# A change to a kernel

A Trainium2 kernel in raw Bass. Each change is traced through the code before it is run; then its result is given, and at the end why.

## The inputs

From the reference program:

~~~python
kernel_name = 'mk_vit_tower_postln_d2_tok_img1024_r4_d89858'
~~~

The reference program's inputs, by name, type and shape:

~~~text
x: float32 [16, 96, 96, 3]
L0_tok_W_proj: float32 [256, 768]
L0_tok_b_proj: float32 [256]
L0_tok_pos_emb: float32 [36, 256]
L0_attn_Wk: float32 [256, 256]
L0_attn_Wq: float32 [256, 256]
L0_attn_Wv: float32 [256, 256]
L0_attn_Wu: float32 [256, 256]
L0_attn_kln_w: float32 [16]
L0_attn_kln_b: float32 [16]
L0_attn_qln_w: float32 [16]
L0_attn_qln_b: float32 [16]
L0_ffn_cn_w1: float32 [256, 256]
L0_ffn_cn_b1: float32 [256]
L0_ffn_cn_w2: float32 [256, 128]
L0_ffn_cn_b2: float32 [128]
L0_ffn_cn_w3: float32 [128, 64]
L0_ffn_cn_b3: float32 [64]
L0_ffn_cn_w4: float32 [64, 1]
L0_ffn_cn_b4: float32 [1]
L0_ffn_gc_w1: float32 [256, 128]
L0_ffn_gc_b1: float32 [128]
L0_ffn_gc_w2: float32 [128, 64]
L0_ffn_gc_b2: float32 [64]
L0_ffn_gc_w3: float32 [64, 1]
L0_ffn_gc_b3: float32 [1]
L0_ffn_adaptive_range: float32 [1]
L1_attn_Wq: float32 [256, 256]
L1_attn_bq: float32 [256]
L1_attn_Wk: float32 [256, 256]
L1_attn_bk: float32 [256]
L1_attn_Wv: float32 [256, 256]
L1_attn_bv: float32 [256]
L1_attn_Wo: float32 [256, 256]
L1_attn_bo: float32 [256]
L1_ffn_Wr: float32 [256, 64]
L1_ffn_br: float32 [64]
L1_ffn_Wup: float32 [64, 256, 64]
L1_ffn_bup: float32 [64, 64]
L1_ffn_Wgate: float32 [64, 256, 64]
L1_ffn_bgate: float32 [64, 64]
L1_ffn_Wdown: float32 [64, 64, 256]
L1_ffn_bdown: float32 [64, 256]
~~~

## The kernel

This version passes the check below. Parts that the changes do not touch are left out, as marked.

~~~python
from contextlib import ExitStack
import numpy as np
import concourse.bass as bass
from concourse import mybir
F32 = mybir.dt.float32
F32R = mybir.dt.float32r
ALU = mybir.AluOpType
ACT = mybir.ActivationFunctionType
AX = mybir.AxisListType
P = 128
B, SEQ, E = 16, 36, 256
NT = B * SEQ
HALF = NT // 2
EC = E // P
KD = 768 // P
HEADS, HD = 16, 16
HPC = P // HD
QP = 64
PAIRS = B // 2
TRI = 3
NTRI = 6
TT, TTN = 96, 6
NX, XH = 64, 64
XP = NX // 2
GROUP = 64
NG = NT // GROUP
NGH = (NG + 1) // 2
BUDGET = NG * 16
EPS = 1e-5
NEG = -1e30
CYCLES = 3
WU = 2 * XP
WS = 4
HS = 4
HEAD = 1
LAG = 2
AHEAD = 3
TURN = {"scores": 6, "shift": 40, "sums": 48, "groups": 51, "selected": 65, "counts": 74, "total": 98}
FB = 3
FP = 2
CST = {}
def _constants():
    parts = []
    at = 0
    def put(name, a):
        nonlocal at
        full = np.zeros((P, a.shape[1]), np.float32)
        full[:a.shape[0]] = a
        CST[name] = (at, a.shape[1])
        parts.append(full)
        at += a.shape[1]
    p = np.arange(P)
    same_head = (p[:, None] // HD == p[None, :] // HD).astype(np.float32)
    put("ident", np.eye(P, dtype=np.float32))
    put("center", np.eye(P, dtype=np.float32) - same_head / HD)
    put("head_mean", same_head / HD)
    put("all_mean", np.full((P, P), 1.0 / E, np.float32))
    put("ones", np.ones((P, P), np.float32))
    put("same_half", (p[:, None] // NX == p[None, :] // NX).astype(np.float32))
    put("same_expert", (p[:, None] % NX == p[None, :] % NX).astype(np.float32))
    put("to_both", (p[:, None] == p[None, :] % NX).astype(np.float32))
    put("to_second", ((p[:, None] + NX) == p[None, :]).astype(np.float32))
    h = np.arange(E) // HD
    put("v_mask", (h[None, :] % TRI == (np.arange(TRI * SEQ) // SEQ)[:, None]).astype(np.float32))
    q = p % QP
# ... lines 66 to 71 left out
    half = HD // 2
# ... lines 73 to 77 left out
    return np.concatenate(parts, axis=1)
CONST = _constants()
PAR = ["kln_w", "kln_b", "qln_w", "qln_b", "b_proj", "b_proj1", "cn_b1", "cn_b11", "cn_b2", "cn_b3", "cn_b4",
       "gc_b1", "gc_b2", "gc_b3", "ar", "bq", "bq1", "bk", "bk1", "bv", "bv1", "bo", "bo1"]
PCOL = {n: i for i, n in enumerate(PAR)}
NPAR = len(PAR)
SHUFFLE = [p - 8 if p % 16 >= 8 else p + 8 for p in range(32)]
def build(nc, d, out):
    ctx = ExitStack()
    with ctx:
        def sb(name, shape, dt=F32):
            return ctx.enter_context(nc.sbuf_tensor(name, shape, dt))
        def sem(name):
            return ctx.enter_context(nc.semaphore(name))
        ps = ctx.enter_context(nc.psum_tensor("ps", [P, 8, 512], F32))
        big_at = -(-nc.sbuf_base // 32) * 32
        big = sb("big", [P, EC * HPC * NT])
        tmp = sb("tmp", [P, 4224])
# ... lines 96 to 100 left out
        wa1 = wa0
# ... lines 102 to 111 left out
        ha = sb("ha", [P, EC, NT])
        hb = sb("hb", [P, EC, NT])
        res = sb("res", [P, EC, NT])
        xc = sb("xc", [P, EC, NT])
        qt = sb("qt", [P, EC, NT + QP])
        kc = res
        def part(area, at, *shape, rows=P):
            n = int(np.prod(shape))
            flat = area[0:rows, at:at + n]
            if len(shape) == 1:
                return flat
            axes = "abcd"[:len(shape)]
            return flat.rearrange(f"p ({' '.join(axes)}) -> p {' '.join(axes)}",
                                  **{x: k for x, k in zip(axes[1:], shape[1:])})
# ... lines 126 to 128 left out
        kb = part(big, 0, EC, HPC, NT)
        sq = part(tmp, 0, EC, NT)
        sd = part(tmp, EC * NT, EC, NT)
        rs = part(tmp, 2 * EC * NT, EC, NT)
        scal = sb("scal", [P, 2, HPC])
        xr = sb("xr", [P, 2, EC, TRI * SEQ])
        vm = part(tmp, 0, 2, 2, E, rows=TRI * SEQ)
        ssb = part(tmp, 1024, 2, HEADS, SEQ)
# ... lines 137 to 142 left out
        cx = sb("cx", [P, EC, NT])
# ... lines 144 to 154 left out
        nk = NG - 1
# ... lines 156 to 184 left out
        cnt = sb("cnt", [P, 2 * nk])
        base = sb("base", [P, nk])
        fs_dram = nc.dram_tensor("fs_dram", (NX, NT), F32, kind="Internal").ap()
# ... lines 188 to 193 left out
        before = xc[:].rearrange("p c n -> p (c n)")[:, 0:2 * NT - NX]
# ... lines 195 to 203 left out
        def C(name, rows=P):
            a, n = CST[name]
            return cst[0:rows, a:a + n]
        def par_col(name, rows=P):
            return par[0:rows, PCOL[name]:PCOL[name] + 1]
        ident = C("ident")
# ... lines 210 to 225 left out
        s_kraw = sem("s_kraw")
        s_qraw = sem("s_qraw")
        s_kcopy = sem("s_kcopy")
        s_sq_k = sem("s_sq_k")
        s_sq_q = sem("s_sq_q")
        s_kvar = sem("s_kvar")
        s_qvar = sem("s_qvar")
        s_sd_k = sem("s_sd_k")
        s_sd_q = sem("s_sd_q")
        s_qk_ready = sem("s_qk_ready")
        s_xr_ready = sem("s_xr_ready")
        s_fs_stored = sem("s_fs_stored")
        s_s_psum = sem("s_s_psum")
# ... lines 239 to 255 left out
        s_x_ready = sem("s_x_ready")
# ... lines 257 to 273 left out
        s_qb_ready = sem("s_qb_ready")
# ... lines 275 to 311 left out
        s_dve_n = sem("s_dve_n")
        s_act_n = sem("s_act_n")
# ... lines 314 to 317 left out
        def hs_(half):
            return slice(half * HALF, (half + 1) * HALF)
        def split(ap):
            return ap.rearrange("p (b t) -> p b t", t=SEQ)
# ... lines 322 to 365 left out
        def layer_in(layer):
            return ha if layer == 0 else hb
        def pass_io(cy):
            return [(hb, res), (res, xc), (xc, res)][cy]
        @block.tensor
        def _(pe):
            def proj(w, x, bank, half_first=True):
                for half in range(2):
                    for c in range(EC):
                        for k in range(EC):
                            ins = pe.matmul(ps[:, bank + 2 * c + half, 0:HALF], w[:, k, c * P:(c + 1) * P],
                                            x[:, k, hs_(half)], start=(k == 0), stop=(k == EC - 1))
                return ins
# ... lines 379 to 394 left out
            def norm_stats(n):
                for half in range(2):
                    pe.wait_ge(s_r_ready, 2 * n + half + 1)
                    for c in range(EC):
                        ins = pe.matmul(ps[:, 4 + half, 0:HALF], C("all_mean"), res[:, c, hs_(half)],
                                        start=(c == 0), stop=(c == EC - 1))
                    ins.then_inc(s_mean_psum, 1)
                for half in range(2):
                    pe.wait_ge(s_sqn_ready, 2 * n + half + 1)
                    for c in range(EC):
                        ins = pe.matmul(ps[:, 6 + half, 0:HALF], C("all_mean"), sq[:, c, hs_(half)],
                                        start=(c == 0), stop=(c == EC - 1))
                    ins.then_inc(s_var_psum, 1)
            def attention(layer):
                x = layer_in(layer)
                w = wa0 if layer == 0 else wa1
                if layer == 0:
                    pe.wait_ge(s_w_ready, 2)
                    pe.wait_ge(s_h0_ready, 4)
                    proj(wkc[:, 0], x, 0).then_inc(s_kraw, 1)
                    proj(wkc[:, 1], x, 4).then_inc(s_qraw, 1)
                    for m, (psum, squares) in enumerate(((s_kvar, s_sq_k), (s_qvar, s_sq_q))):
                        pe.wait_ge(squares, 1)
                        pe.wait_ge(s_kcopy, m + 1)
                        buf = sq if m == 0 else sd
                        for half in range(2):
                            for c in range(EC):
                                ins = pe.matmul(ps[:, 4 * m + 2 * c + half, 0:HALF], C("head_mean"),
                                                buf[:, c, hs_(half)], start=True, stop=True)
                        ins.then_inc(psum, 1)
                else:
                    pe.wait_ge(s_ld_a1, 16)
                    pe.wait_ge(s_x_ready, 4)
                    proj(wa1[:, 1], x, 0).then_inc(s_kraw, 1)
                    proj(wa1[:, 0], x, 4).then_inc(s_qraw, 1)
                pe.wait_ge(s_ld_a0v, 16)
                def scores(n, i):
                    if i >= 2:
                        pe.wait_ge(s_s_read if layer == 0 else s_sub_ready, n - 1)
                    for j in range(2):
                        b = 2 * i + j
                        for c in range(EC):
                            ins = pe.matmul(ps[QP * j:QP * j + QP, 2 * (i % 2) + c, 0:HPC * SEQ],
                                            qt[:, c, b * SEQ:b * SEQ + QP], kb[:, c, :, b * SEQ:(b + 1) * SEQ],
                                            start=True, stop=True)
                    ins.then_inc(s_s_psum, 1)
                def values(n, i):
                    if n:
                        pe.wait_ge(s_vm_ready, n)
                    for j in range(2):
                        pe.wait_ge(s_xr_ready, 2 * n + j + 1)
                        for k in range(EC):
                            ins = pe.matmul(ps[0:TRI * SEQ, 6, j * E:(j + 1) * E], xr[:, j, k, :], w[:, 2, k, :],
                                            start=(k == 0), stop=(k == EC - 1))
                    ins.then_inc(s_v_psum, 1)
# ... lines 450 to 463 left out
                def weigh(n):
                    pe.wait_ge(s_turned, n + layer + 1)
                    pe.wait_ge(s_vm_ready, n + 1)
                    if n:
                        pe.wait_ge(s_o_ready, n)
                    for j in range(2):
                        for t in range(NTRI):
                            a, b_ = TRI * HD * t, min(TRI * HD * (t + 1), E)
                            ins = pe.matmul(ps[QP * j:QP * j + QP, 7, a:b_], pt[:, n % 2, t, QP * j:QP * j + QP],
                                            vm[:, n % 2, j, a:b_], start=True, stop=True)
                    ins.then_inc(s_o_psum, 1)
                n0 = PAIRS * layer
                pe.wait_ge(s_qk_ready, layer + 1)
                for i in range(PAIRS + 2):
                    if i < PAIRS:
                        scores(n0 + i, i)
                    if i >= 1:
                        turn(i - 1)
                    if i < PAIRS:
                        values(n0 + i, i)
                    if 1 <= i <= PAIRS:
                        weigh(n0 + i - 1)
                pe.wait_ge(s_turned, (PAIRS + 1) * (layer + 1))
                proj(w[:, 3], cx, 0).then_inc(s_u_psum, 1)
            attention(0)
            norm_stats(0)
# ... lines 490 to 494 left out
            pe.wait_ge(s_g1r, 1)
            pe.matmul(ps[0:64, 3, 336:336 + B], gw2, gg1[:], start=True, stop=True).then_inc(s_g2p, 1)
            pe.wait_ge(s_g2r, 1)
            pe.matmul(ps[:, 3, 352:352 + B], gw3, gg2[:], start=True, stop=True).then_inc(s_g3p, 1)
            pe.wait_ge(s_ld_cn, 16)
            pe.wait_ge(s_g3r, 1)
# ... lines 501 to 527 left out
            norm_stats(1)
            attention(1)
            norm_stats(2)
            both = C("to_both", NX)
            def route(step):
                if step == "scores":
                    pe.wait_ge(s_sc_ready, 1)
                    for i in range(TTN // 2):
                        ins = pe.transpose(ps[:, 3, i * TT:(i + 1) * TT],
                                           sc[:, i, :, :].rearrange("p h e -> p (h e)"), ident[0:TT, 0:TT])
                    ins.then_inc(s_tr_psum, 1)
                elif step == "shift":
                    pe.wait_ge(s_srt_ready, 1)
                    pe.matmul(ps[0:NX, 2, 0:HALF], ident[:, NX:P], srt[:], start=True, stop=True).then_inc(s_sh_psum, 1)
                elif step == "sums":
                    pe.wait_ge(s_st_ready, 1)
                    pe.matmul(ps[:, 1, 0:2 * NG], both, st[:], start=True, stop=True).then_inc(s_st_psum, 1)
                elif step == "groups":
                    pe.wait_ge(s_dg_ready, 1)
                    for j, bank in enumerate((0, 2)):
                        pe.matmul(ps[:, bank, 0:HALF], C("ones", NX),
                                  dg[:].rearrange("p g e -> p (g e)")[:, hs_(j)], start=True, stop=True)\
                          .then_inc(s_g_psum, 1)
                elif step == "selected":
                    pe.wait_ge(s_d_ready, 2)
                    pe.matmul(ps[:, 1, 0:NG], C("same_expert"), sel[:], start=True, stop=True).then_inc(s_d_psum, 1)
                elif step == "counts":
                    pe.wait_ge(s_cnt_ready, nk)
                    pe.matmul(ps[:, 2, 0:nk], C("same_expert"), cnt[:, 0:nk], start=True, stop=False)
                    pe.matmul(ps[:, 2, 0:nk], C("to_second"), cnt[:, nk:2 * nk], start=False, stop=True)\
                      .then_inc(s_cnt_psum, 1)
                elif step == "total":
                    pe.wait_ge(s_mk_ready, 1)
                    pe.matmul(ps[:, 3, 0:HALF], C("same_half"), msc[:], start=True, stop=True).then_inc(s_sum_psum, 1)
            pe.wait_ge(s_ld_wr, 32)
            pe.wait_ge(s_x_ready, 6)
            for i in range(TTN):
                for k in range(EC):
# ... lines 566 to 617 left out
        def _(act):
            act.wait_ge(s_ld_par, 16)
            act.wait_ge(s_ld_cst, 16)
            act.memzero(qt[:, :, NT:NT + QP]).then_inc(s_act_n, 1)
            for m in range(2):
                act.wait_ge(s_w_psum, m + 1)
                act.activation(wkc[:, m].rearrange("p c n -> p (c n)"), ps[:, 4 + m, :], ACT.Copy)\
                   .then_inc(s_w_ready, 1)
            def bank4(first, half=None):
                return ps[:, first:first + 4, 0:HALF].rearrange("p (c h) n -> p c h n", c=EC)
            def halves(x):
                return x[:, :, 0:NT].rearrange("p c (h n) -> p c h n", h=2)
            def norm(n):
                for half in range(2):
                    act.wait_ge(s_xc_ready, 2 * n + half + 1)
                    act.activation(sq[:, :, hs_(half)], xc[:, :, hs_(half)], ACT.Square).then_inc(s_sqn_ready, 1)
                for half in range(2):
                    act.wait_ge(s_var_psum, 2 * n + half + 1)
                    act.activation(sd[:, 0, hs_(half)], ps[:, 6 + half, 0:HALF], ACT.Sqrt, bias=C("eps"))\
                       .then_inc(s_sdn_ready, 1)
            def attention(layer):
                if layer == 0:
                    act.wait_ge(s_kcopy, 1)
                    act.activation(sq, kc[:], ACT.Square).then_inc(s_sq_k, 1)
                    act.wait_ge(s_kcopy, 2)
                    act.activation(sd, cx[:], ACT.Square).then_inc(s_sq_q, 1)
                    for m, (psum, done, buf) in enumerate(((s_kvar, s_sd_k, sq), (s_qvar, s_sd_q, sd))):
                        act.wait_ge(psum, 1)
                        for c in range(EC):
                            ins = act.activation(halves(buf)[:, c], bank4(4 * m)[:, c], ACT.Sqrt, bias=C("eps"))
                        ins.then_inc(done, 1)
                else:
                    for m, (psum, bias, buf) in enumerate(((s_kraw, "bk", kc), (s_qraw, "bq", cx))):
                        act.wait_ge(psum, 2)
                        for c in range(EC):
                            ins = act.activation(halves(buf)[:, c], bank4(4 * m)[:, c], ACT.Identity,
                                                 bias=par_col(bias + ("1" if c else "")))
                        ins.then_inc(s_qb_ready, 1)
                n0 = PAIRS * layer
                def exps(n):
                    act.wait_ge(s_sub_ready, n + 1)
                    if n >= 2:
                        act.wait_ge(s_turn_psum, n - 1 + layer)
                        act.wait_ge(s_rs_done, n - 1)
                    act.activation(psb[:, n % 2, 0:HEADS, :], ssb[:, n % 2], ACT.Exp, scale=0.25)\
                       .then_inc(s_p_ready, 1)
                def keep_turned(i):
                    n = n0 + i
                    act.wait_ge(s_turn_psum, n + layer + 1)
                    if i < PAIRS:
                        if n >= 2:
                            act.wait_ge(s_o_psum, n - 1)
                        ins = act.activation(pt[:, n % 2].rearrange("p (a t) q -> p a (t q)", a=2),
                                             ps[0:TRI * SEQ, 4:6, 0:3 * P], ACT.Copy)
                    if i >= 1:
                        for c in range(EC):
                            dst = cx[:, c, 2 * (i - 1) * SEQ:2 * i * SEQ].rearrange("p (j t) -> p j t", j=2)
                            src = ps[:, 4 + c, 3 * P:4 * P].rearrange("p (j q) -> p j q", j=2)[:, :, 0:SEQ]
                            if layer == 0:
                                ins = act.activation(dst, src, ACT.Copy)
                            else:
                                ins = act.activation(dst, src, ACT.Identity, bias=par_col("bv1" if c else "bv"))
                    ins.then_inc(s_turned, 1)
                for i in range(PAIRS + 2):
                    if i >= 1:
                        keep_turned(i - 1)
                    if i < PAIRS:
                        exps(n0 + i)
            attention(0)
            norm(0)
            act.wait_ge(s_g1p, 1)
            act.activation(gg1[:], ps[:, 3, 320:320 + B], ACT.Gelu, bias=par_col("gc_b1"), scale=1.0 / SEQ)\
               .then_inc(s_g1r, 1)
            act.wait_ge(s_g2p, 1)
            act.activation(gg2[:], ps[0:64, 3, 336:336 + B], ACT.Gelu, bias=par_col("gc_b2", 64)).then_inc(s_g2r, 1)
            act.wait_ge(s_g3p, 1)
            act.wait_ge(s_pool_ready, 1)
            act.activation(gth[:], ps[:, 3, 352:352 + B], ACT.Tanh, bias=gco[:, 1:2], scale=0.5).then_inc(s_g3r, 1)
            for cy in range(CYCLES):
                for half in range(2):
# ... lines 698 to 719 left out
            def split_weights(u):
                if u >= WS:
                    if u - WS < WU:
                        act.wait_ge(s_ug_psum, u - WS + 1)
                    else:
                        act.wait_ge(s_y_psum, u - WS - WU + 1)
                w_ = w_in[:, u].rearrange("p c n -> p (c n)") if u < WU else wdown[:, u - WU]
                act.activation(w_parts[:, u % WS, 0], w_, ACT.Copy).then_inc(s_whi_ready, 1)
# ... lines 728 to 735 left out
            def split_hidden(p):
                act.wait_ge(s_hw_ready, p + 1)
                if p >= HS:
                    act.wait_ge(s_y_psum, p - HS + 1)
                act.activation(h_parts[:, p % HS, 0], hw[p % 3], ACT.Copy).then_inc(s_hhi_ready, 1)
            for u in range(WU):
# ... lines 742 to 753 left out
                else:
                    act.activation(vv[:, p % 2].rearrange("p (h n) -> p h n", h=2), ps[:, bank:bank + 2, 0:HALF],
                                   ACT.Identity, bias=bgate[:, p:p + 1]).then_inc(s_ug_ready, 1)
            for p in range(XP):
                if p >= HEAD:
# ... lines 759 to 761 left out
            act.wait_ge(s_ag_ready, TTN)
            act.activation(sdf[:], ag[:, :, 1], ACT.Sqrt, bias=C("eps", TT)).then_inc(s_sdn_ready, 1)
        @block.gpsimd
        def _(pool):
            for j in range(2):
                pool.memset(psb[:, j, HEADS:NTRI * TRI, :], 0.0).then_inc(s_pool_n, 1)
            for layer in range(2):
                x = layer_in(layer)
                if layer == 0:
                    pool.wait_ge(s_h0_ready, 4)
                else:
                    pool.wait_ge(s_x_ready, 4)
                for i in range(PAIRS):
                    if layer or i:
                        pool.wait_ge(s_v_psum, PAIRS * layer + i)
                    for j in range(2):
                        b = 2 * i + j
                        rep = x[:, :, b * SEQ:(b + 1) * SEQ].unsqueeze(2).to_broadcast([P, EC, TRI, SEQ])
                        pool.tensor_copy(xr[:, j].rearrange("p k (r t) -> p k r t", r=TRI), rep).then_inc(s_xr_ready, 1)
            pool.wait_ge(s_ld_cst, 16)
            pool.wait_ge(s_x_ready, 6)
            pool.memset(sel[:], 0.0).then_inc(s_pool_n, 1)
            for i, (rows, first) in enumerate(((slice(0, NX), 0), (slice(NX, P), NG - NGH))):
                at = NT - NX + NX * first
                pool.wait_ge(s_pool_n, 3 + 3 * i)
                pool.memset(before[rows, 0:at], 1.0).then_inc(s_pool_n, 1)
                pool.tensor_copy(before[rows, at:at + NX], C("before")[rows, :]).then_inc(s_pool_n, 1)
                pool.memset(before[rows, at + NX:2 * NT - NX], 0.0).then_inc(s_pool_n, 1)
            pool.wait_ge(s_pool_n, 9)
            def split_weights(u):
                pool.wait_ge(s_whi_ready, u + 1)
                w_ = w_in[:, u].rearrange("p c n -> p (c n)") if u < WU else wdown[:, u - WU]
                pool.tensor_tensor(w_parts[:, u % WS, 1], w_, w_parts[:, u % WS, 0].bitcast(F32), ALU.subtract)\
                    .then_inc(s_wlo_ready, 1)
# ... lines 796 to 806 left out
        def _(v):
            marked = [0]
            def mark(ins):
                marked[0] += 1
                return ins.then_inc(s_dve_n, 1)
            def chain(ins):
                mark(ins)
                v.wait_ge(s_dve_n, marked[0])
# ... lines 815 to 824 left out
            for c in range(EC):
                for half in range(2):
                    v.tensor_tensor(split(ha[:, c, hs_(half)]), split(ps[:, 2 * c + half, 0:HALF]),
                                    posb[:, c].unsqueeze(1).to_broadcast([P, B // 2, SEQ]), ALU.add)\
                     .then_inc(s_h0_ready, 1)
            def halves(x):
                return x[:, :, 0:NT].rearrange("p c (h n) -> p c h n", h=2)
            def norm(n, dst):
                for half in range(2):
                    v.wait_ge(s_mean_psum, 2 * n + half + 1)
                    v.wait_ge(s_r_ready, 2 * n + half + 1)
                    v.tensor_tensor(xc[:, :, hs_(half)], res[:, :, hs_(half)],
                                    ps[:, 4 + half, 0:HALF].unsqueeze(1).to_broadcast([P, EC, HALF]), ALU.subtract)\
                     .then_inc(s_xc_ready, 1)
                for half in range(2):
                    v.wait_ge(s_sdn_ready, 2 * n + half + 1)
                    chain(v.reciprocal(rs[:, 0, hs_(half)], sd[:, 0, hs_(half)]))
                    if half == 0:
                        v.wait_ge(s_xc_ready, 2 * n + 2)
                    v.tensor_tensor(dst[:, :, hs_(half)], xc[:, :, hs_(half)],
                                    rs[:, 0, hs_(half)].unsqueeze(1).to_broadcast([P, EC, HALF]), ALU.mult)\
                     .then_inc(s_x_ready, 1)
            def attention(layer):
                if layer == 0:
                    for j, col in enumerate(("kln_w", "kln_b")):
                        mark(v.tensor_scalar(scal[:, j], C("head_of"), par_col(col), None, ALU.mult))
                    v.wait_ge(s_kraw, 1)
                    for c in range(EC):
                        for half in range(2):
                            ins = v.tensor_copy(kc[:, c, hs_(half)], ps[:, 2 * c + half, 0:HALF])
                    ins.then_inc(s_kcopy, 1)
                    v.wait_ge(s_qraw, 1)
                    for c in range(EC):
                        for half in range(2):
                            ins = v.tensor_copy(cx[:, c, hs_(half)], ps[:, 4 + 2 * c + half, 0:HALF])
                    ins.then_inc(s_kcopy, 1)
                    v.wait_ge(s_kcopy, 2)
                    v.wait_ge(s_sd_k, 1)
                    chain(v.reciprocal(rs[:], sq[:]))
                    chain(v.tensor_tensor(kc[:], kc[:], rs[:], ALU.mult))
                    for h in range(HPC):
                        for c in range(EC):
                            mark(v.tensor_scalar(kb[:, c, h, :], kc[:, c, :], scal[:, 0, h:h + 1],
                                                     scal[:, 1, h:h + 1], ALU.mult, ALU.add))
                    v.wait_ge(s_sd_q, 1)
                    chain(v.reciprocal(rs[:], sd[:]))
                    chain(v.tensor_tensor(cx[:], cx[:], rs[:], ALU.mult))
                    v.wait_ge(s_act_n, 1)
                    v.tensor_scalar(qt[:, :, 0:NT], cx[:], par_col("qln_w"), par_col("qln_b"), ALU.mult, ALU.add)\
                     .then_inc(s_qk_ready, 1)
                else:
                    cosb = C("cos").unsqueeze(1).to_broadcast([P, EC * B, SEQ])
                    sinb = C("sin").unsqueeze(1).to_broadcast([P, EC * B, SEQ])
                    def blocks(x):
                        return x[:, :, 0:NT].rearrange("p c (b t) -> p (c b) t", t=SEQ) if x is not qt else None
                    v.wait_ge(s_qb_ready, 1)
                    chain(v.stream_shuffle(rs[:], kc[:], SHUFFLE))
                    mark(v.tensor_tensor(blocks(rs), blocks(rs), sinb, ALU.mult))
                    chain(v.tensor_tensor(blocks(kc), blocks(kc), cosb, ALU.mult))
                    chain(v.tensor_tensor(kc[:], kc[:], rs[:], ALU.add))
                    for h in range(HPC):
                        for c in range(EC):
                            mark(v.tensor_scalar(kb[:, c, h, :], kc[:, c, :], C("head_of")[:, h:h + 1], None,
                                                     ALU.mult))
                    v.wait_ge(s_qb_ready, 2)
                    v.wait_ge(s_dve_n, marked[0])
                    chain(v.stream_shuffle(rs[:], cx[:], SHUFFLE))
                    mark(v.tensor_tensor(blocks(rs), blocks(rs), sinb, ALU.mult))
                    chain(v.tensor_tensor(blocks(cx), blocks(cx), cosb, ALU.mult))
                    v.tensor_tensor(qt[:, :, 0:NT], cx[:], rs[:], ALU.add).then_inc(s_qk_ready, 1)
                n0 = PAIRS * layer
                def spread(a):
                    return a.unsqueeze(2).to_broadcast([P, HEADS, SEQ])
                def keep_values(n):
                    v.wait_ge(s_v_psum, n + 1)
                    if n >= 2:
                        v.wait_ge(s_o_psum, n - 1)
                    v.tensor_tensor(vm[:, n % 2], ps[0:TRI * SEQ, 6, :].rearrange("p (j e) -> p j e", j=2),
                                    C("v_mask", TRI * SEQ).unsqueeze(1).to_broadcast([TRI * SEQ, 2, E]), ALU.mult)\
                     .then_inc(s_vm_ready, 1)
                def shift(n, i):
# ... lines 906 to 911 left out
                    if layer == 0:
                        causal = C("causal").unsqueeze(1).unsqueeze(1).to_broadcast([P, EC, HPC, SEQ])
                        v.tensor_tensor(sh, pss, causal, ALU.add).then_inc(s_s_read, 1)
                        v.wait_ge(s_s_read, n + 1)
                        chain(v.tensor_reduce(mx[:, a], ssb[:, a], AX.X, ALU.max))
# ... lines 917 to 922 left out
                def sums(n):
                    a = n % 2
                    v.wait_ge(s_p_ready, n + 1)
                    v.tensor_reduce(sm[:, a], psb[:, a, 0:HEADS, :], AX.X, ALU.add).then_inc(s_rs_done, 1)
                    v.wait_ge(s_rs_done, n + 1)
                    chain(v.reciprocal(rc[:, a], sm[:, a]))
                def keep_weighed(n):
                    a = n % 2
                    v.wait_ge(s_o_psum, n + 1)
                    if n >= 2:
                        v.wait_ge(s_turn_psum, n + layer)
                    v.tensor_tensor(osb[:, a].rearrange("p (h d) -> p h d", d=HD),
                                    ps[:, 7, 0:E].rearrange("p (h d) -> p h d", d=HD),
                                    rc[:, a].unsqueeze(2).to_broadcast([P, HEADS, HD]), ALU.mult)\
                     .then_inc(s_o_ready, 1)
# ... lines 938 to 1147 left out
def _layout(a):
    def chunks(w):
        return np.ascontiguousarray(w.reshape(-1, P, w.shape[1]).transpose(1, 0, 2))
    x = a["x"].reshape(B, 6, 16, 6, 16, 3).transpose(2, 4, 5, 0, 1, 3).reshape(768, NT)
    cols = {
        "kln_w": np.tile(a["L0_attn_kln_w"], HPC), "kln_b": np.tile(a["L0_attn_kln_b"], HPC),
        "qln_w": np.tile(a["L0_attn_qln_w"], HPC), "qln_b": np.tile(a["L0_attn_qln_b"], HPC),
        "b_proj": a["L0_tok_b_proj"], "cn_b1": a["L0_ffn_cn_b1"], "cn_b2": a["L0_ffn_cn_b2"],
        "cn_b3": a["L0_ffn_cn_b3"], "cn_b4": np.tile(a["L0_ffn_cn_b4"], P), "gc_b1": a["L0_ffn_gc_b1"],
        "gc_b2": a["L0_ffn_gc_b2"], "gc_b3": np.tile(a["L0_ffn_gc_b3"], P), "ar": np.tile(a["L0_ffn_adaptive_range"], P),
# ... lines 1158 to 1164 left out
    def top(w, rows=P):
        full = np.zeros((rows, w.shape[1]), np.float32)
        full[:w.shape[0]] = w
        return full
    cw = np.concatenate([chunks(a["L0_ffn_cn_w1"]).reshape(P, -1), chunks(a["L0_ffn_cn_w2"]).reshape(P, -1),
                         a["L0_ffn_cn_w3"], top(np.tile(a["L0_ffn_cn_w4"], (1, P)))], axis=1)
    gw = np.concatenate([chunks(a["L0_ffn_gc_w1"]).reshape(P, -1), a["L0_ffn_gc_w2"],
                         top(np.tile(a["L0_ffn_gc_w3"], (1, P)))], axis=1)
    def experts_in(w):
        return w.reshape(XP, 2, EC, P, XH).transpose(3, 0, 2, 1, 4).reshape(P, XP, E)
    return {
# ... lines 1176 to 1180 left out
        "cw": cw, "gw": gw, "wr": chunks(a["L1_ffn_Wr"]), "br": np.tile(a["L1_ffn_br"][None, :], (TT, 1)),
        "bdown": np.tile(a["L1_ffn_bdown"], (2, 1)), "bup": a["L1_ffn_bup"].reshape(XP, P).T,
# ... lines 1183 to 1186 left out
def kernel(**inputs):
    import concourse.bacc as _bacc
    from concourse.bass_utils import run_bass_kernel_spmd as _run
    arrays = {k: np.ascontiguousarray(v) for k, v in _layout({k: np.asarray(v) for k, v in inputs.items()}).items()}
    nc = _bacc.Bacc("TRN2", target_bir_lowering=False, num_devices=1)
    d = {k: nc.dram_tensor(k + "_in", v.shape, F32, kind="ExternalInput").ap() for k, v in arrays.items()}
    out = nc.dram_tensor("out", (NT, E), F32, kind="ExternalOutput").ap()
    build(nc, d, out)
    r = _run(nc, [{k + "_in": v for k, v in arrays.items()}], core_ids=[0])
    return r.results[0]["out"].reshape(B, SEQ, E)
~~~

## The check

Each version is built for the chip and then run in the instruction-level simulator with its race detector on. The run must end, and the outputs must be finite and agree with the reference within bounds. A version can fail by a data race, a semaphore race, a deadlock, NaN or inf, wrong values, a read of memory that it has not written, or a refusal by the build. The simulator fills memory that was never written with NaN and refuses most reads of bytes that still belong to an earlier tile. The race detector takes semaphore waits and drains, with what follows from them, as order. Queue order serves between TensorE's matmuls and transposes, except in the row-tile case below; on another engine it does not order a compute instruction's write after an earlier compute instruction's read, whatever the distance. It also counts as data races, when nothing orders them, two engines on one PSUM bank and 32-partition quadrant, reads included; two matmuls from different row tiles of one tiling mode into one bank and quadrant; and two Pool instructions in which different Q7 cores both read or both write the same 16 partitions, the cores being counted from each operand's start partition. A wait on an engine's compute instruction covers its earlier compute instructions. Most reads of SBUF or PSUM bytes last written under another tensor's name are refused, padding included.

## Change 1, to the kernel above

~~~diff
--- before.py
+++ after.py
@@ -16,6 +16,8 @@
 HEADS, HD = 16, 16
 HPC = P // HD
 QP = 64
+QT = NT // 4
+DVE_HEADS = 5
 PAIRS = B // 2
 TRI = 3
 NTRI = 6
@@ -53,13 +55,14 @@
     same_head = (p[:, None] // HD == p[None, :] // HD).astype(np.float32)
     put("ident", np.eye(P, dtype=np.float32))
     put("center", np.eye(P, dtype=np.float32) - same_head / HD)
-    put("head_mean", same_head / HD)
+    row = np.arange(32)
+    put("head_rows", np.concatenate([(row[None, :] % (HPC * EC) == c * HPC + p[:, None] // HD) / HD
+                                     for c in range(EC)], axis=1))
+    put("head_back", np.concatenate([p[:, None] % 32 == c * HPC + p[None, :] // HD for c in range(EC)], axis=1))
     put("all_mean", np.full((P, P), 1.0 / E, np.float32))
     put("ones", np.ones((P, P), np.float32))
     put("same_half", (p[:, None] // NX == p[None, :] // NX).astype(np.float32))
     put("same_expert", (p[:, None] % NX == p[None, :] % NX).astype(np.float32))
-    put("to_both", (p[:, None] == p[None, :] % NX).astype(np.float32))
-    put("to_second", ((p[:, None] + NX) == p[None, :]).astype(np.float32))
     h = np.arange(E) // HD
     put("v_mask", (h[None, :] % TRI == (np.arange(TRI * SEQ) // SEQ)[:, None]).astype(np.float32))
     q = p % QP
@@ -130,6 +133,8 @@
         sq = part(tmp, 0, EC, NT)
         sd = part(tmp, EC * NT, EC, NT)
         rs = part(tmp, 2 * EC * NT, EC, NT)
+        hsd = part(tmp, 2 * EC * NT, 2, QT)
+        hrs = part(tmp, 2 * EC * NT + 2 * QT, 2, QT)
         scal = sb("scal", [P, 2, HPC])
         xr = sb("xr", [P, 2, EC, TRI * SEQ])
         vm = part(tmp, 0, 2, 2, E, rows=TRI * SEQ)
@@ -229,10 +234,21 @@
         s_sq_k = sem("s_sq_k")
         s_sq_q = sem("s_sq_q")
         s_kvar = sem("s_kvar")
+        s_back_first = sem("s_back_first")
+        s_rope_n = sem("s_rope_n")
+        s_qswap_ready = sem("s_qswap_ready")
+        s_q1_psum = sem("s_q1_psum")
+        s_k1_psum = sem("s_k1_psum")
+        s_kb2_ready = sem("s_kb2_ready")
+        s_kb_ready = sem("s_kb_ready")
+        s_q_ready = sem("s_q_ready")
+        s_qhat_ready = sem("s_qhat_ready")
+        s_khat_ready = sem("s_khat_ready")
+        s_back_psum = sem("s_back_psum")
+        s_hrs_ready = sem("s_hrs_ready")
+        s_hsd_ready = sem("s_hsd_ready")
+        s_scal_ready = sem("s_scal_ready")
         s_qvar = sem("s_qvar")
-        s_sd_k = sem("s_sd_k")
-        s_sd_q = sem("s_sd_q")
-        s_qk_ready = sem("s_qk_ready")
         s_xr_ready = sem("s_xr_ready")
         s_fs_stored = sem("s_fs_stored")
         s_s_psum = sem("s_s_psum")
@@ -408,6 +424,16 @@
             def attention(layer):
                 x = layer_in(layer)
                 w = wa0 if layer == 0 else wa1
+                def back(m):
+                    pe.wait_ge(s_hrs_ready, m + 1)
+                    for t in (0, 2, 1, 3):
+                        if t == 1:
+                            pe.wait_ge(s_back_first, 2 * m + 2)
+                        for c in range(EC):
+                            ins = pe.matmul(ps[:, 4 * m + 2 * (t // 2) + c, (t % 2) * QT:(t % 2 + 1) * QT],
+                                            C("head_back")[32 * t:32 * t + 32, c * P:(c + 1) * P],
+                                            hrs[32 * t:32 * t + 32, m], start=True, stop=True)
+                        ins.then_inc(s_back_psum if t % 2 else s_back_first, 1)
                 if layer == 0:
                     pe.wait_ge(s_w_ready, 2)
                     pe.wait_ge(s_h0_ready, 4)
@@ -417,16 +443,26 @@
                         pe.wait_ge(squares, 1)
                         pe.wait_ge(s_kcopy, m + 1)
                         buf = sq if m == 0 else sd
-                        for half in range(2):
+                        for t in range(4):
                             for c in range(EC):
-                                ins = pe.matmul(ps[:, 4 * m + 2 * c + half, 0:HALF], C("head_mean"),
-                                                buf[:, c, hs_(half)], start=True, stop=True)
+                                ins = pe.matmul(ps[32 * t:32 * t + 32, 4 * m, 0:QT],
+                                                C("head_rows")[:, 32 * c:32 * c + 32], buf[:, c, t * QT:(t + 1) * QT],
+                                                start=(c == 0), stop=(c == EC - 1))
                         ins.then_inc(psum, 1)
+                        if m == 1:
+                            back(0)
+                    back(1)
                 else:
                     pe.wait_ge(s_ld_a1, 16)
-                    pe.wait_ge(s_x_ready, 4)
-                    proj(wa1[:, 1], x, 0).then_inc(s_kraw, 1)
-                    proj(wa1[:, 0], x, 4).then_inc(s_qraw, 1)
+                    for half in range(2):
+                        pe.wait_ge(s_x_ready, 3 + half)
+                        for m, psum in ((1, s_k1_psum), (0, s_q1_psum)):
+                            for c in range(EC):
+                                for k in range(EC):
+                                    ins = pe.matmul(ps[:, 4 * (1 - m) + 2 * c + half, 0:HALF],
+                                                    wa1[:, m, k, c * P:(c + 1) * P], x[:, k, hs_(half)],
+                                                    start=(k == 0), stop=(k == EC - 1))
+                            ins.then_inc(psum, 1)
                 pe.wait_ge(s_ld_a0v, 16)
                 def scores(n, i):
                     if i >= 2:
@@ -439,6 +475,8 @@
                                             start=True, stop=True)
                     ins.then_inc(s_s_psum, 1)
                 def values(n, i):
+                    if i == 0:
+                        pe.wait_ge(s_qhat_ready if layer == 0 else s_qb_ready, 2 + 2 * layer)
                     if n:
                         pe.wait_ge(s_vm_ready, n)
                     for j in range(2):
@@ -473,8 +511,13 @@
                                             vm[:, n % 2, j, a:b_], start=True, stop=True)
                     ins.then_inc(s_o_psum, 1)
                 n0 = PAIRS * layer
-                pe.wait_ge(s_qk_ready, layer + 1)
+                pe.wait_ge(s_kb_ready, 2 * layer + 2)
+                pe.wait_ge(s_q_ready, 2 * layer + 1)
                 for i in range(PAIRS + 2):
+                    if i == PAIRS // 2 - 1:
+                        pe.wait_ge(s_q_ready, 2 * layer + 2)
+                    if i == PAIRS // 2:
+                        pe.wait_ge(s_kb2_ready, layer + 1)
                     if i < PAIRS:
                         scores(n0 + i, i)
                     if i >= 1:
@@ -528,7 +571,7 @@
             norm_stats(1)
             attention(1)
             norm_stats(2)
-            both = C("to_both", NX)
+            both = C("same_expert", NX)
             def route(step):
                 if step == "scores":
                     pe.wait_ge(s_sc_ready, 1)
@@ -553,8 +596,9 @@
                     pe.matmul(ps[:, 1, 0:NG], C("same_expert"), sel[:], start=True, stop=True).then_inc(s_d_psum, 1)
                 elif step == "counts":
                     pe.wait_ge(s_cnt_ready, nk)
-                    pe.matmul(ps[:, 2, 0:nk], C("same_expert"), cnt[:, 0:nk], start=True, stop=False)
-                    pe.matmul(ps[:, 2, 0:nk], C("to_second"), cnt[:, nk:2 * nk], start=False, stop=True)\
+                    pe.matmul(ps[0:NX, 2, 0:nk], C("same_expert")[:, 0:NX], cnt[:, 0:nk], start=True, stop=True)
+                    pe.matmul(ps[NX:P, 2, 0:nk], C("same_expert")[:, NX:P], cnt[:, 0:nk], start=True, stop=False)
+                    pe.matmul(ps[NX:P, 2, 0:nk], ident[0:NX, 0:NX], cnt[0:NX, nk:2 * nk], start=False, stop=True)\
                       .then_inc(s_cnt_psum, 1)
                 elif step == "total":
                     pe.wait_ge(s_mk_ready, 1)
@@ -636,23 +680,41 @@
                     act.activation(sd[:, 0, hs_(half)], ps[:, 6 + half, 0:HALF], ACT.Sqrt, bias=C("eps"))\
                        .then_inc(s_sdn_ready, 1)
             def attention(layer):
+                def spread_keys(half, first, last):
+                    for h in range(first, last):
+                        for c in range(EC):
+                            if layer == 0:
+                                ins = act.activation(kb[:, c, h, hs_(half)], kc[:, c, hs_(half)], ACT.Identity,
+                                                     bias=scal[:, 1, h:h + 1], scale=scal[:, 0, h:h + 1])
+                            else:
+                                ins = act.activation(kb[:, c, h, hs_(half)], kc[:, c, hs_(half)], ACT.Copy,
+                                                     scale=C("head_of")[:, h:h + 1])
+                    return ins
                 if layer == 0:
                     act.wait_ge(s_kcopy, 1)
                     act.activation(sq, kc[:], ACT.Square).then_inc(s_sq_k, 1)
                     act.wait_ge(s_kcopy, 2)
                     act.activation(sd, cx[:], ACT.Square).then_inc(s_sq_q, 1)
-                    for m, (psum, done, buf) in enumerate(((s_kvar, s_sd_k, sq), (s_qvar, s_sd_q, sd))):
+                    for m, psum in enumerate((s_kvar, s_qvar)):
                         act.wait_ge(psum, 1)
-                        for c in range(EC):
-                            ins = act.activation(halves(buf)[:, c], bank4(4 * m)[:, c], ACT.Sqrt, bias=C("eps"))
-                        ins.then_inc(done, 1)
+                        act.activation(hsd[:, m], ps[:, 4 * m, 0:QT], ACT.Sqrt, bias=C("eps")).then_inc(s_hsd_ready, 1)
+                    act.wait_ge(s_scal_ready, 1)
+                    act.wait_ge(s_khat_ready, 1)
+                    spread_keys(0, DVE_HEADS, HPC).then_inc(s_kb_ready, 1)
+                    for half in range(2):
+                        act.wait_ge(s_qhat_ready, half + 1)
+                        act.activation(qt[:, :, hs_(half)], cx[:, :, hs_(half)], ACT.Identity, bias=par_col("qln_b"),
+                                       scale=par_col("qln_w")).then_inc(s_q_ready, 1)
                 else:
-                    for m, (psum, bias, buf) in enumerate(((s_kraw, "bk", kc), (s_qraw, "bq", cx))):
-                        act.wait_ge(psum, 2)
-                        for c in range(EC):
-                            ins = act.activation(halves(buf)[:, c], bank4(4 * m)[:, c], ACT.Identity,
-                                                 bias=par_col(bias + ("1" if c else "")))
-                        ins.then_inc(s_qb_ready, 1)
+                    for half in range(2):
+                        for m, (psum, bias, buf) in enumerate(((s_k1_psum, "bk", kc), (s_q1_psum, "bq", cx))):
+                            act.wait_ge(psum, half + 1)
+                            for c in range(EC):
+                                ins = act.activation(buf[:, c, hs_(half)], ps[:, 4 * m + 2 * c + half, 0:HALF],
+                                                     ACT.Identity, bias=par_col(bias + ("1" if c else "")))
+                            ins.then_inc(s_qb_ready, 1)
+                    act.wait_ge(s_khat_ready, 3)
+                    spread_keys(0, DVE_HEADS, HPC).then_inc(s_kb_ready, 1)
                 n0 = PAIRS * layer
                 def exps(n):
                     act.wait_ge(s_sub_ready, n + 1)
@@ -683,6 +745,12 @@
                         keep_turned(i - 1)
                     if i < PAIRS:
                         exps(n0 + i)
+                    if i == 0:
+                        act.wait_ge(s_khat_ready, 2 * layer + 2)
+                    if i < 3:
+                        ins = spread_keys(1, 3 * i, min(3 * i + 3, HPC))
+                        if i == 2:
+                            ins.then_inc(s_kb2_ready, 1)
             attention(0)
             norm(0)
             act.wait_ge(s_g1p, 1)
@@ -772,6 +840,17 @@
                 else:
                     pool.wait_ge(s_x_ready, 4)
                 for i in range(PAIRS):
+                    if layer and i == 1:
+                        def blocks(x):
+                            return x[:, :, hs_(1)].rearrange("p c (b t) -> p c b t", t=SEQ)
+                        cosb = C("cos").unsqueeze(1).unsqueeze(1).to_broadcast([P, EC, B // 2, SEQ])
+                        sinb = C("sin").unsqueeze(1).unsqueeze(1).to_broadcast([P, EC, B // 2, SEQ])
+                        pool.wait_ge(s_qswap_ready, 1)
+                        pool.tensor_tensor(blocks(ha), blocks(ha), sinb, ALU.mult).then_inc(s_rope_n, 1)
+                        pool.tensor_tensor(blocks(cx), blocks(cx), cosb, ALU.mult).then_inc(s_rope_n, 1)
+                        pool.wait_ge(s_rope_n, 2)
+                        pool.tensor_tensor(qt[:, :, hs_(1)], cx[:, :, hs_(1)], ha[:, :, hs_(1)], ALU.add)\
+                            .then_inc(s_q_ready, 1)
                     if layer or i:
                         pool.wait_ge(s_v_psum, PAIRS * layer + i)
                     for j in range(2):
@@ -847,7 +926,8 @@
             def attention(layer):
                 if layer == 0:
                     for j, col in enumerate(("kln_w", "kln_b")):
-                        mark(v.tensor_scalar(scal[:, j], C("head_of"), par_col(col), None, ALU.mult))
+                        ins = v.tensor_scalar(scal[:, j], C("head_of"), par_col(col), None, ALU.mult)
+                    ins.then_inc(s_scal_ready, 1)
                     v.wait_ge(s_kraw, 1)
                     for c in range(EC):
                         for half in range(2):
@@ -859,39 +939,59 @@
                             ins = v.tensor_copy(cx[:, c, hs_(half)], ps[:, 4 + 2 * c + half, 0:HALF])
                     ins.then_inc(s_kcopy, 1)
                     v.wait_ge(s_kcopy, 2)
-                    v.wait_ge(s_sd_k, 1)
-                    chain(v.reciprocal(rs[:], sq[:]))
-                    chain(v.tensor_tensor(kc[:], kc[:], rs[:], ALU.mult))
-                    for h in range(HPC):
-                        for c in range(EC):
-                            mark(v.tensor_scalar(kb[:, c, h, :], kc[:, c, :], scal[:, 0, h:h + 1],
-                                                     scal[:, 1, h:h + 1], ALU.mult, ALU.add))
-                    v.wait_ge(s_sd_q, 1)
-                    chain(v.reciprocal(rs[:], sd[:]))
-                    chain(v.tensor_tensor(cx[:], cx[:], rs[:], ALU.mult))
-                    v.wait_ge(s_act_n, 1)
-                    v.tensor_scalar(qt[:, :, 0:NT], cx[:], par_col("qln_w"), par_col("qln_b"), ALU.mult, ALU.add)\
-                     .then_inc(s_qk_ready, 1)
+                    for m in range(2):
+                        v.wait_ge(s_hsd_ready, m + 1)
+                        v.reciprocal(hrs[:, m], hsd[:, m]).then_inc(s_hrs_ready, 1)
+                    for m, (x_, done) in enumerate(((kc, s_khat_ready), (cx, s_qhat_ready))):
+                        for half in range(2):
+                            v.wait_ge(s_back_psum, 2 * m + half + 1)
+                            v.tensor_tensor(x_[:, :, hs_(half)], x_[:, :, hs_(half)],
+                                            ps[:, 4 * m + 2 * half:4 * m + 2 * half + 2, 0:HALF], ALU.mult).then_inc(done, 1)
+                        if m == 0:
+                            v.wait_ge(s_scal_ready, 1)
+                            v.wait_ge(s_khat_ready, 1)
+                            for h in range(DVE_HEADS):
+                                for c in range(EC):
+                                    ins = v.tensor_scalar(kb[:, c, h, hs_(0)], kc[:, c, hs_(0)], scal[:, 0, h:h + 1],
+                                                          scal[:, 1, h:h + 1], ALU.mult, ALU.add)
+                            ins.then_inc(s_kb_ready, 1)
                 else:
-                    cosb = C("cos").unsqueeze(1).to_broadcast([P, EC * B, SEQ])
-                    sinb = C("sin").unsqueeze(1).to_broadcast([P, EC * B, SEQ])
-                    def blocks(x):
-                        return x[:, :, 0:NT].rearrange("p c (b t) -> p (c b) t", t=SEQ) if x is not qt else None
-                    v.wait_ge(s_qb_ready, 1)
-                    chain(v.stream_shuffle(rs[:], kc[:], SHUFFLE))
-                    mark(v.tensor_tensor(blocks(rs), blocks(rs), sinb, ALU.mult))
-                    chain(v.tensor_tensor(blocks(kc), blocks(kc), cosb, ALU.mult))
-                    chain(v.tensor_tensor(kc[:], kc[:], rs[:], ALU.add))
-                    for h in range(HPC):
-                        for c in range(EC):
-                            mark(v.tensor_scalar(kb[:, c, h, :], kc[:, c, :], C("head_of")[:, h:h + 1], None,
-                                                     ALU.mult))
-                    v.wait_ge(s_qb_ready, 2)
-                    v.wait_ge(s_dve_n, marked[0])
-                    chain(v.stream_shuffle(rs[:], cx[:], SHUFFLE))
-                    mark(v.tensor_tensor(blocks(rs), blocks(rs), sinb, ALU.mult))
-                    chain(v.tensor_tensor(blocks(cx), blocks(cx), cosb, ALU.mult))
-                    v.tensor_tensor(qt[:, :, 0:NT], cx[:], rs[:], ALU.add).then_inc(s_qk_ready, 1)
+                    cosb = C("cos").unsqueeze(1).unsqueeze(1).to_broadcast([P, EC, B // 2, SEQ])
+                    sinb = C("sin").unsqueeze(1).unsqueeze(1).to_broadcast([P, EC, B // 2, SEQ])
+                    def blocks(x, half):
+                        return x[:, :, hs_(half)].rearrange("p c (b t) -> p c b t", t=SEQ)
+                    for half in range(2):
+                        v.wait_ge(s_qb_ready, 2 * half + 1)
+                        mark(v.stream_shuffle(xc[:, :, hs_(half)], kc[:, :, hs_(half)], SHUFFLE))
+                        v.wait_ge(s_qb_ready, 2 * half + 2)
+                        shuffled = v.stream_shuffle(ha[:, :, hs_(half)], cx[:, :, hs_(half)], SHUFFLE)
+                        if half == 0:
+                            mark(shuffled)
+                        else:
+                            shuffled.then_inc(s_qswap_ready, 1)
+                        v.wait_ge(s_dve_n, marked[0] - (1 if half == 0 else 0))
+                        mark(v.tensor_tensor(blocks(xc, half), blocks(xc, half), sinb, ALU.mult))
+                        if half == 0:
+                            v.wait_ge(s_dve_n, marked[0] - 1)
+                            mark(v.tensor_tensor(blocks(ha, half), blocks(ha, half), sinb, ALU.mult))
+                        mark(v.tensor_tensor(blocks(kc, half), blocks(kc, half), cosb, ALU.mult))
+                        if half == 0:
+                            mark(v.tensor_tensor(blocks(cx, half), blocks(cx, half), cosb, ALU.mult))
+                            v.wait_ge(s_dve_n, marked[0] - 1)
+                        else:
+                            v.wait_ge(s_dve_n, marked[0])
+                        v.tensor_tensor(kc[:, :, hs_(half)], kc[:, :, hs_(half)], xc[:, :, hs_(half)], ALU.add)\
+                         .then_inc(s_khat_ready, 1)
+                        if half == 0:
+                            v.wait_ge(s_dve_n, marked[0])
+                            v.tensor_tensor(qt[:, :, hs_(half)], cx[:, :, hs_(half)], ha[:, :, hs_(half)], ALU.add)\
+                             .then_inc(s_q_ready, 1)
+                            v.wait_ge(s_khat_ready, 3)
+                            for h in range(DVE_HEADS):
+                                for c in range(EC):
+                                    ins = v.tensor_scalar(kb[:, c, h, hs_(0)], kc[:, c, hs_(0)],
+                                                          C("head_of")[:, h:h + 1], None, ALU.mult)
+                            ins.then_inc(s_kb_ready, 1)
                 n0 = PAIRS * layer
                 def spread(a):
                     return a.unsqueeze(2).to_broadcast([P, HEADS, SEQ])
~~~

### Trace

1. Inventory, in diff order.
- Constants: `QT`=144, `DVE_HEADS`=5; `head_mean`, `to_both`, `to_second` go; `head_rows` (64 columns) and `head_back` (256) come.
- `hsd` at tmp 2304..2592 and `hrs` at 2592..2880, inside `rs`.
- Fourteen semaphores added, three removed.
- PE: `back(m)`; statistics in quadrants of bank 4m; layer 1 projections by half; new waits in `values` and the pair loop; `both` and "counts" rewritten.
- ACT: `spread_keys`, `hsd`, qt in layer 0, halved biases in layer 1, late key halves in the loop.
- Pool: second query half of the rotation.
- DVE: `scal`, `hrs`, in-place scaling, five key heads, halved rotation through `xc` and `ha`.

2. Constants. `head_rows` is [128,32] per c: row r takes heads with r%16 = 8c+p//16, over 16. Summing c=0,1 gives each of 16 heads' mean, twice over 32 rows. `head_back` selects p%32 = 8c+col//16, so rows 16..31 of each block weigh zero and nothing counts twice. Constant width changes by 320-384 = -64 columns. `same_expert` restricted to rows 0..63 equals p == q%64, the old `to_both`.

3. Statistics. For t=0..3 the output is `ps[32t:32t+32, 4m, 0:144]`, K=128, M=32, start at c=0. The Trainium skill's PSUM page has the start flag clear bits per bank and written quadrant, so t=1 leaves t=0's sum alone. All 128 partitions are written before `hsd` reads them, so the reciprocal sees no unwritten row. Bank 0 was emptied by the DVE copy counted in `s_kcopy` 1, bank 4 by `s_kcopy` 2.

4. Do `back` matmuls from different row tiles collide? t=0 writes banks 4m, 4m+1 from rows 0..31; t=2 writes 4m+2, 4m+3 from rows 64..95. t=1 returns to t=0's banks from rows 32..63, but `pe.wait_ge(s_back_first, 2 * m + 2)` stands first: 2 for m=0, 4 for m=1. t=3 follows that wait too and meets t=2's banks. Columns 0..143 and 144..287 are disjoint, and start clears bits, not data. Operands both start at 32t. The collision is closed.

5. Does `back` overwrite something being read? `hrs` m comes from `hsd` m, after ACT's read of bank 4m. DVE reads banks 4m..4m+1 after `s_back_psum` 2m+1, when t=0 and t=1 are done; PE then writes only 4m+2, 4m+3 or the other four. The shape [128,2,288] matches (c,n).

6. Layer 0 keys and queries. `s_scal_ready` is on the second `scal` write and covers the first. DVE does khat 1, 2, then kb heads 0..4 of half 0; ACT waits khat 1 and does heads 5..7. `s_kb_ready` 2 needs both engines, in either order. The DVE increment follows its reads of banks 0..3, so scores may write them. `values` waits `s_qhat_ready` 2 before banks 6 and 7, and turn at 4, 5 comes later. ACT's `s_q_ready` covers its earlier memzero of qt's padding, replacing the removed `s_act_n` wait.

7. Does a score read qt ahead of its half? The window is 64 wide: i=2, b=5 reads 180..243. i=3, b=7 reads 252..315, crossing 288. The wait for `s_q_ready` 2*layer+2 sits at i=3, just before it. Keys of b=7 end at 288; b=8 starts half 1 at i=4, behind `s_kb2_ready`.

8. Could that late key wait hang? ACT issues heads 0..2 after exps at i=0, 3..5 at i=1, 6..7 at i=2, then increments. Its i=2 work needs scores 2 and turn 1, which PE issues by its i=2, before the wait at i=4. khat 2 or 4 is issued by DVE before its loop. No cycle.

9. Layer 1 by halves: PE enters at `s_x_ready` 3 while norm's second half is still running. Half 0 writes banks 0, 2, 4, 6. Bank 6 was read by the Sqrt leading to `s_x_ready` 3; bank 4 was read by the first subtraction, earlier on DVE. Banks 5 and 7 wait for 4. ACT overwriting res half 0 is also safe: both subtractions precede the first reciprocal. scores use bank 1 only after ACT's kb increment, which follows all biases; `values` waits `s_qb_ready` 4.

10. DVE counters, starting at M. Half 0: xc shuffle M+1, ha shuffle M+2, wait M+1, xc·sin M+3, wait M+2, ha·sin M+4, kc·cos M+5, cx·cos M+6, wait M+5, key sum, wait M+6, query sum. Half 1: shuffle M+7, waited, xc·sin M+8, kc·cos M+9, waited, key sum. Both shuffles' reads are finished before kc or cx is overwritten. The xc overwrite after norm's read is ordered through `s_x_ready`, PE and ACT's `s_qb_ready`.

11. Pool half. `s_qswap_ready` follows ha's second-half shuffle, so ha and ACT's cx are ready and the shuffle's cx read is done. The constants' arrival reaches Pool through ACT's cst wait and that chain. `s_rope_n` 2 separates the products from the sum; operands start at partition 0. Can Pool's increment satisfy the wait for `s_q_ready` 3? DVE's increment is an earlier DVE instruction than the swap Pool waits on, so the order is fixed.

12. cx reuse: ACT's output writes to cx columns from 288 come at pairs 4 and up, whose scores follow the `s_q_ready` wait at i=3, so Pool's (or, in layer 0, ACT's) cx reads are over. Columns below 288 follow `s_q_ready` 1 or 3. kc half 1 is last read before `s_kb2_ready`, ahead of the output projection and the rewriting of res.

13. Counts: partitions 0..63 one group; 64..127 K=128 with start, then K=64 without, adding cnt[j] to row 64+j as `to_second` did. The two accumulating matmuls differ in tiling mode and both begin at row 0, so the row-tile rule is not met; order is PE's queue.

14. Operand rules: ACT scale and bias are [P,1] fp32 operands, which the ScalarE page allows; whether the builder takes Copy with a pointer scale is not visible, though nothing printed forbids it. Aliases of `ha` and tmp in left-out lines are unseen; `hsd`/`hrs` lie inside the old `rs`.

15. Forecast: a pass. The riskiest access is t=1's write into t=0's banks, closed by the `s_back_first` wait; next is the window at i=3, closed by the `s_q_ready` wait. Remaining doubt lies in the unseen aliases and Copy's pointer scale.

Verdict before the run: it passes the check (chance of passing: 82 in 100).

### Result

The version passed the check.

## Why change 1 passed

A near version failed with a data race:

~~~text
PsumBankConflict: PSUM bank conflict (core 0): PE WRITE(ps) and the earlier PE WRITE(ps) both use PSUM bank 0, partitions 0-31, and nothing orders them: the earlier instruction is PE instruction #65 and engine PE is only synchronized with PE instructions through #56. PSUM collision: two Tensor Engine matmuls from different row tiles (stationary operands at SBUF partitions 0 and 32, tiling mode 32x128) write the same PSUM bank quadrant (partitions 0-127 and 0-127) without ordering. The PE array runs different row tiles of one tiling mode concurrently; on trn2 this is NRT error 1004 (PSUM_COLLISION) at 4 or more fp32 columns per matmul and silently wrong sums at 1-2 columns.
[cut]
~~~

From that version to this one (the hunks that bear on the fault; 2 others are left out):

~~~diff
--- before.py
+++ after.py
@@ -235,4 +235,5 @@
         s_sq_q = sem("s_sq_q")
         s_kvar = sem("s_kvar")
+        s_back_first = sem("s_back_first")
         s_rope_n = sem("s_rope_n")
         s_qswap_ready = sem("s_qswap_ready")
@@ -426,11 +427,12 @@
                 def back(m):
                     pe.wait_ge(s_hrs_ready, m + 1)
-                    for t in range(4):
+                    for t in (0, 2, 1, 3):
+                        if t == 1:
+                            pe.wait_ge(s_back_first, 2 * m + 2)
                         for c in range(EC):
-                            ins = pe.matmul(ps[:, 4 * m + 2 * c + t // 2, (t % 2) * QT:(t % 2 + 1) * QT],
+                            ins = pe.matmul(ps[:, 4 * m + 2 * (t // 2) + c, (t % 2) * QT:(t % 2 + 1) * QT],
                                             C("head_back")[32 * t:32 * t + 32, c * P:(c + 1) * P],
                                             hrs[32 * t:32 * t + 32, m], start=True, stop=True)
-                        if t % 2:
-                            ins.then_inc(s_back_psum, 1)
+                        ins.then_inc(s_back_psum if t % 2 else s_back_first, 1)
                 if layer == 0:
                     pe.wait_ge(s_w_ready, 2)
@@ -942,5 +947,5 @@
                             v.wait_ge(s_back_psum, 2 * m + half + 1)
                             v.tensor_tensor(x_[:, :, hs_(half)], x_[:, :, hs_(half)],
-                                            ps[:, 4 * m + half:4 * m + half + 3:2, 0:HALF], ALU.mult).then_inc(done, 1)
+                                            ps[:, 4 * m + 2 * half:4 * m + 2 * half + 2, 0:HALF], ALU.mult).then_inc(done, 1)
                         if m == 0:
                             v.wait_ge(s_scal_ready, 1)
~~~

The riskiest place is `back(m)`. Its four `t` use K=32 row tiles starting at partitions 0, 32, 64 and 96, so the array may run them together.

The near version ran `for t in range(4)` into bank `4 * m + 2 * c + t // 2`. For m=0 that puts t=0 and t=1 both in banks 0 and 2. Its message fits: bank 0, stationary operands at partitions 0 and 32, instruction #65 not covered by PE's synchronisation through #56.

Here the order is `(0, 2, 1, 3)` and the bank is `4 * m + 2 * (t // 2) + c`. The unordered first pair uses separate banks: t=0 writes 4m and 4m+1, t=2 writes 4m+2 and 4m+3. Before t=1 returns to the first two, `pe.wait_ge(s_back_first, 2 * m + 2)` requires both increments: 2 for m=0, 4 for m=1. t=3 stands behind the same wait, and t=1 and t=3 use different banks. DVE's read changed to the contiguous pair `4 * m + 2 * half:4 * m + 2 * half + 2`.

The deciding rule is in the message and on the PSUM page: queue order does not protect one bank and quadrant from matmuls of different row tiles of one tiling mode. Both give error 1004 at 4 or more columns; these have 144. This version on a chip: not run.

The trace in hindsight. Step 4 decided it: it named the row-tile collision, the bank pairs and the wait values 2 and 4. Those recount correctly, as does step 5's match of DVE's reads to `s_back_psum`. The window 252..315 in step 7, the marks up to M+9 in step 10 and the split of `s_q_ready` in step 11 also hold.



Step 14's doubt about Copy with a pointer scale is settled for the build and the simulator. Step 14 also left the aliases of `ha` and tmp in left-out lines unseen; the pass shows no fault from them in the run. Steps 8 and 12 lean in part on the left-out body of `turn`.

To carry over. When a matmul is cut into K=32 row tiles, list bank and start partition for each tile, and require a semaphore wait or an explicit drain between tiles of one tiling mode with different start rows that share a bank and quadrant, even at disjoint columns.
